# A change to a kernel

A Trainium2 kernel in Tile. Each change is traced through the code before it is run; then its result is given, and at the end why.

## The inputs

The reference program's inputs, by name, type and shape:

~~~text
x: float32 [2708, 512]
adj: int32 [2708, 2708]
L0_gnn_W_nb: float32 [512, 512]
L0_gnn_b_nb: float32 [512]
L0_gnn_W_line: float32 [512, 512]
L0_gnn_b_line: float32 [512]
L1_gnn_W_self: float32 [512, 512]
L1_gnn_b_self: float32 [512]
L1_gnn_W_nb: float32 [512, 512]
L1_gnn_b_nb: float32 [512]
L1_gnn_W_comb: float32 [1024, 512]
L1_gnn_b_comb: float32 [512]
L2_gnn_W: float32 [8, 512, 64]
L2_gnn_a: float32 [8, 128]
L3_gnn_W1: float32 [8, 512, 64]
L3_gnn_a1: float32 [8, 128]
L3_gnn_Wo: float32 [512, 512]
L3_gnn_ao: float32 [1024]
L3_gnn_lin1_w: float32 [512, 1024]
L3_gnn_lin1_b: float32 [1024]
L3_gnn_lin2_w: float32 [1024, 512]
L3_gnn_lin2_b: float32 [512]
~~~

## The kernel

This version passes the check below. Parts that the changes do not touch are left out, as marked.

~~~python
from contextlib import ExitStack, nullcontext
from itertools import chain
import concourse.bass as bass
import concourse.tile as tile
from concourse import mybir, bass_isa
from concourse.masks import make_identity
from concourse._compat import with_exitstack
F32 = mybir.dt.float32
F32R = mybir.dt.float32r
BF16 = mybir.dt.bfloat16
F8 = mybir.dt.float8e4
AF = mybir.ActivationFunctionType
OP = mybir.AluOpType
AX = mybir.AxisListType
PSUM = bass.MemoryType.PSUM
P = 128
D = 512
KD = D // P
EPS = 1e-5
ALPHA = 0.2
KEEP = 64.0
NO = -128.0
RANGE = 32.0
STEP = 2.0 ** 68
# ... lines 25 to 34 left out
):
    nc = tc.nc
    N = x.shape[0]
    NT = -(-N // P)
    FULL = N // P
    H, HO = l2_w.shape[0], l2_w.shape[2]
    HC = HO + 1
    FF = l3_lin1_w.shape[1]
    KF = FF // P
    def rows(t):
        return min(P, N - t * P)
    def bcast(vec, n):
        return bass.AP(tensor=vec.tensor, offset=vec.offset, ap=[[0, P], [1, n]])
    const = ctx.enter_context(tc.tile_pool(name="const", bufs=1))
    big = ctx.enter_context(tc.tile_pool(name="big", bufs=1))
    dram = ctx.enter_context(tc.tile_pool(name="dram", bufs=1, space=bass.MemoryType.DRAM))
    ident = const.tile([P, P], F32, name="ident")
    make_identity(nc, ident)
    identb = const.tile([P, P], BF16, name="identb")
    nc.vector.tensor_copy(identb, ident)
    G = 8
    ones = const.tile([P, P], F32, name="ones")
    nc.vector.memset(ones, 1.0)
    half = const.tile([P, 1], F32, name="half")
    nc.vector.memset(half, -0.5)
    iso = const.tile([P, NT], F32, name="iso")
    has = const.tile([P, NT], F32, name="has")
    rdeg = const.tile([P, NT], F32, name="rdeg")
    rkeep = const.tile([P, NT], F32, name="rkeep")
    dcol = const.tile([P, NT, H], F32, name="dcol")
    nc.vector.memset(dcol, 0.0)
    maskT = big.tile([P, NT, NT * P], F8, name="maskT")
    r0_dram = dram.tile([N, D], F32, name="r0_dram")
    x1_dram = dram.tile([N, D], F32, name="x1_dram")
    z1_dram = dram.tile([N, D], F32, name="z1_dram")
    x2_dram = dram.tile([N, D], F32, name="x2_dram")
    x3_dram = dram.tile([N, D], F32, name="x3_dram")
    o_dram = dram.tile([N, D], F32, name="o_dram")
    oT_dram, rc_dram = [], []
    behind = []
    def pe(ins):
        for i in ins.ins if isinstance(ins.ins, tuple) else (ins.ins,):
            if behind:
                tc.add_manual_dep(i, behind[0], mybir.DependencyInfo(
                    mybir.DependencyClass.NoSync, mybir.DependencyReason.DATA), reason="order")
            behind[:] = [i.name]
    def as_it_comes(ins):
        return ins
    def layer_norm(pool, y, n, dst, on_scalar=False):
        st = pool.tile([P, 6], F32, name="ln_st")
        nc.vector.bn_stats(st[:n], y)
        mv = pool.tile([P, 2], F32, name="ln_mv")
        nc.vector.bn_aggr(mv[:n], st[:n])
        rs = pool.tile([P, 1], F32, name="ln_rs")
        nc.vector.tensor_scalar(rs[:n], mv[:n, 1:2], EPS, None, op0=OP.add)
        nc.gpsimd.tensor_tensor(rs[:n], rs[:n], half[:n], OP.pow)
        if not on_scalar:
            nc.vector.tensor_scalar(dst, y, mv[:n, 0:1], rs[:n], op0=OP.subtract, op1=OP.mult)
            return
        nc.vector.scalar_tensor_tensor(mv[:n, 0:1], mv[:n, 0:1], -1.0, rs[:n], op0=OP.mult, op1=OP.mult)
        nc.scalar.activation(dst, y, AF.Identity, bias=mv[:n, 0:1], scale=rs[:n])
    def transposed(pool, psum, src, n, name, order=as_it_comes):
        ps = psum.tile([P, KD, P], F32, name="ps_tr")
        for k in range(KD):
            order(nc.tensor.transpose(ps[:, k, :n], src[:, k * P:(k + 1) * P], ident[:n, :n]))
        dst = pool.tile([P, KD, P], F32, name=name)
        nc.scalar.copy(dst[:, :, :n], ps[:, :, :n])
        return dst
    def transpose_weight(room, psum, dst, src):
        for ki in range(KD):
            wr = room[ki]
            nc.sync.dma_start(wr, src[ki * P:(ki + 1) * P, :])
            ps = psum.tile([P, KD, P], F32, name="ps_tr")
            for ko in range(KD):
                pe(nc.tensor.transpose(ps[:, ko, :], wr[:, ko * P:(ko + 1) * P], ident))
            nc.vector.tensor_copy(dst[:, :, ki * P:(ki + 1) * P], ps)
    fast = ctx.enter_context(ExitStack())
    ahead = fast.enter_context(tc.tile_pool(name="ahead", bufs=2))
    def weight_tile():
        return ahead.tile([P, KD, 2, D // 2 + H], F32, name="w", bufs=1)
    def weight():
        return weight_tile().rearrange("p k a c -> p (k a c)")[:, :KD * D].rearrange("p (k c) -> p k c", k=KD)
    def early(first, n, make):
        made = {}
        def get(i, **how):
            for j in range(len(made), min(i + first + 1, n)):
                made[j] = make(j, **how)
            return made[i]
        return get
    def load_weight(dst, src, queue):
        queue.dma_start(dst, src.rearrange("(k p) c -> p k c", p=P))
    def fetched(src, t, n, pool=ahead, name="rows", bufs=None):
        x_ = pool.tile([P, D], F32, name=name, bufs=bufs or (3 if pool is ahead else None))
        nc.sync.dma_start(x_[:n], src[t * P:t * P + n, :])
        return x_[:n]
    def head_weights(dst, src, k):
        return dst.rearrange("p (h o) -> p h o", h=H), src[:, k * P:(k + 1) * P, :].rearrange("h p o -> p h o")
    def one_weight(dst, src, k):
        return dst, src[k * P:(k + 1) * P, :]
    def head_vectors(a):
        return [bass.AP(tensor=a.tensor, offset=a.offset + i * HO, ap=[[0, P], [2 * HO, H], [1, HO]]) for i in range(2)]
    def one_vector(a):
        return [bass.AP(tensor=a.tensor, offset=a.offset + i * D, ap=[[0, P], [D, 1], [1, D]]) for i in range(2)]
    atts = ((l2_w, head_weights, head_vectors(l2_a), H), (l3_w1, head_weights, head_vectors(l3_a1), H),
            (l3_wo, one_weight, one_vector(l3_ao), 1))
    wa = const.tile([P, 3, KD, 2, H], F32, name="wa")
    def leaky(dst, u):
        return nc.vector.scalar_tensor_tensor(dst, u, 0.01, u, op0=OP.mult, op1=OP.max)
    with ExitStack() as phase:
        yp = phase.enter_context(tc.tile_pool(name="y", bufs=1))
        cnts = yp.tile([P, NT], F32, name="cnts")
        nc.vector.memset(cnts, 1.0)
        over = yp.tile([P, 1], BF16, name="over")
        nc.vector.memset(over, 0.5)
        gate = yp.tile([P, 1], F32, name="gate")
        nc.vector.memset(gate, -STEP / 2)
        weight2 = yp.tile([P, KD, D], F32, name="weight2")
        yH = yp.tile([P, NT, D], F32R, name="yH")
        yL = yp.tile([P, NT, D], F32R, name="yL")
        nc.gpsimd.memset(yH[:, NT - 1, :].bitcast(F32), 0.0)
        nc.gpsimd.memset(yL[:, NT - 1, :].bitcast(F32), 0.0)
        ps_tr = phase.enter_context(tc.tile_pool(name="ps_tr", bufs=2, space=PSUM))
        ps_mm = phase.enter_context(tc.tile_pool(name="ps_mm", bufs=1, space=PSUM))
        ps_a = phase.enter_context(tc.tile_pool(name="ps_a", bufs=4, space=PSUM))
        sums = lambda dtype=F32, shape=(P, D): ps_a.tile(list(shape), dtype, name="acc", tag="acc")
        sm = phase.enter_context(tc.tile_pool(name="l01", bufs=2))
        def bias(src):
            b = sm.tile([P, D], F32, name="bias", bufs=1)
            nc.scalar.dma_start(b, src)
            return b
        highs = {}
        def keep_y(t, n, pm):
            highs[t] = nc.scalar.copy(yH[:n, t, :], pm[:n])
            return nc.vector.tensor_sub(yL[:n, t, :], pm[:n], yH[:n, t, :].bitcast(F32))
        def product(xT, n, w, which, order=as_it_comes):
            pm = ps_mm.tile([P, D], F32, name=f"pm{which}")
            for k in range(KD):
                order(nc.tensor.matmul(pm[:n], xT[:, k, :n], w[:, k, :], start=(k == 0), stop=(k == KD - 1)))
            return pm
        HERE = NT - 8
        cuts = [(b, min(b + 4, NT)) for b in range(0, NT, 4)]
        cuts = cuts[-1:] + cuts[:-1]
        turns = [t for b in cuts for t in range(*b)]
        def load_mask(i, m):
            n = rows(turns[i])
            nc.gpsimd.dma_start(m[:n], adj[turns[i] * P:turns[i] * P + n, :], max_dma_last_dim=N * 2)
            return m
        def count(i, m):
            t, n = turns[i], rows(turns[i])
            nc.scalar.activation(m[:n], m[:n], AF.Sigmoid, bias=gate[:n], scale=STEP, accum_out=cnts[:n, t:t + 1])
        def place(i, m, places, part, of):
            n = rows(turns[i])
            c0, c1 = N * part // of, N * (part + 1) // of
            nc.vector.tensor_tensor_scan(places[:n, :c1 - c0], m[:n, c0:c1], over[:n].to_broadcast([n, c1 - c0]),
                                         places[:n, c0 - N * (part - 1) // of - 1:][:, :1] if part else -KEEP - 0.5,
                                         OP.add, OP.min)
            return nc.vector.tensor_mul(m[:n, c0:c1], m[:n, c0:c1], places[:n, :c1 - c0])
# ... lines 192 to 205 left out
        def rows_of(src):
            return early(2, NT, lambda t: fetched(src, t, rows(t)))
        with ExitStack() as ph:
            st = ph.enter_context(tc.tile_pool(name="l0a", bufs=1))
# ... lines 210 to 220 left out
            masks = early(1, HERE, lambda i: load_mask(i, st.tile([P, N], BF16, name="m", bufs=3)))
# ... lines 222 to 225 left out
            for t in range(NT):
# ... lines 227 to 237 left out
                if now:
                    m, places = masks(counted), st.tile([P, N // 2], BF16, name="places", bufs=1)
# ... lines 240 to 244 left out
                u = sm.tile([P, D], F32, name="u")
# ... lines 246 to 253 left out
        with ExitStack() as ph:
            st = ph.enter_context(tc.tile_pool(name="l0b", bufs=1))
            b_nb = bias(bcast(l0_b_nb, D))
            def kept(b, j):
                w = (b[1] - b[0]) * P
                kT = st.tile([P, 4 * P], F32R, name="kT", bufs=2)
                made = nc.scalar.activation(kT[:, :w], maskT[:, j, b[0] * P:b[0] * P + w], AF.Relu, scale=-1.0)
                return kT, made
            def other_masks():
                def room(i):
                    r = (ahead.tile([P, 2 * KD * (D + 2 * H)], BF16, name="w", tag="w", bufs=1) if i % 2 else
                         st.tile([P, 2 * KD * D], BF16, name="spare", tag="spare"))
                    m = r[:, :N]
                    load_mask(i, m)
                    return m, r[:, N:N + N // 4 + 1]
                got = {HERE: room(HERE)}
                for i in range(HERE, NT):
# ... lines 271 to 284 left out
                    psum = (ps_mm.tile([P, G, P], BF16, name=f"pm{k % 2}") for k in range(3))
# ... lines 286 to 290 left out
            def reciprocals(ts_):
                nc.vector.tensor_scalar(has[:, ts_], cnts[:, ts_], 0.5, None, op0=OP.is_gt)
                one = rkeep[:, ts_]
                nc.vector.tensor_scalar(one, cnts[:, ts_], KEEP, 1.0, op0=OP.min, op1=OP.max)
                nc.vector.reciprocal(one, one)
            def finish(ts_, us):
                for t in ts_:
                    n, u = rows(t), us[t]
                    r0 = fetched(r0_dram, t, n)
                    nc.vector.tensor_add(u[:n], u[:n], b_nb[:n])
                    leaky(u[:n], u[:n])
                    yield
                    nc.vector.scalar_tensor_tensor(u[:n], u[:n], has[:n, t:t + 1], r0, op0=OP.mult, op1=OP.add)
                    layer_norm(sm, u[:n], n, u[:n])
                    nc.gpsimd.dma_start(x1_dram[t * P:t * P + n, :], u[:n])
                    yield
            wnb, wself = [], weight2
            acc = sm.tile([P, D], F32, name="u")
            bias1 = sm.tile([P, D], F32, name="bias1", bufs=1)
            def weights1():
                spare = st.tile([P, KD, D], F32, name="spare", tag="spare")
                first = weight()
                nc.sync.dma_start(bias1, bcast(l1_b_comb, D))
                for i, (w_in, b_in, wc, dst) in enumerate(((l1_w_self, l1_b_self, first, wself),
                                                           (l1_w_nb, l1_b_nb, spare, None))):
                    bc = sm.tile([P, KD], F32, name="bc")
# ... lines 317 to 334 left out
                pm = ps_mm.tile([P, D], F32, name="pm1")
# ... lines 336 to 338 left out
            def vectors():
                spare = st.tile([P, KD, D], F32, name="spare", tag="spare")
                steps = [(layer, i, k) for layer in range(len(atts)) for i in range(2) for k in range(KD)]
                def load(s):
                    layer, i, k = steps[s]
                    w_src, w_view, a_srcs, heads = atts[layer]
                    ab, wr = spare[:, s // KD % 2, :], spare[:, 2 + s % 2, :]
                    if k == 0:
                        nc.sync.dma_start(ab.rearrange("p (h o) -> p h o", h=heads), a_srcs[i])
                    nc.sync.dma_start(*w_view(wr, w_src, k))
                    return ab, wr
# ... lines 350 to 360 left out
            for i, b in enumerate(cuts):
# ... lines 362 to 380 left out
                for t in ts_:
                    n = rows(t)
                    us[t] = st.tile([P, D], F32, name=f"u{t - b[0]}")
                    nc.scalar.activation(us[t][:n], pa[t][:n], AF.Copy, scale=rkeep[:n, t:t + 1])
                todo = finish(ts_, us)
            for _ in both:
                pass
            xs = rows_of(x1_dram)
            xTs = early(0, NT, lambda t: transposed(ahead, ps_tr, xs(t), rows(t), "xT"))
            for t in range(NT):
                n = rows(t)
# ... lines 392 to 397 left out
                u = sm.tile([P, D], F32, name="u")
                nc.vector.tensor_add(u[:n], pm[:n], bias1[:n])
                nc.gpsimd.dma_start(z1_dram[t * P:t * P + n, :], u[:n])
                next(todo, None)
        with ExitStack() as ph:
            st = ph.enter_context(tc.tile_pool(name="l1b", bufs=2))
            for t in range(NT):
                n = rows(t)
                x1 = fetched(x1_dram, t, n, st, "x1")
                z1 = fetched(z1_dram, t, n, st, "z1")
                pa = sums()
                for g0 in range(0, NT, G):
                    g1 = min(g0 + G, NT)
                    mf = st.tile([P, G, P], F32R, name="mf")
# ... lines 412 to 416 left out
                u = sm.tile([P, D], F32, name="u")
                nc.vector.scalar_tensor_tensor(u[:n], pa[:n], rdeg[:n, t:t + 1], z1, op0=OP.mult, op1=OP.add)
                nc.vector.scalar_tensor_tensor(u[:n], u[:n], 0.0, x1, op0=OP.max, op1=OP.add)
                layer_norm(sm, u[:n], n, u[:n])
                nc.gpsimd.dma_start(x2_dram[t * P:t * P + n, :], u[:n])
    late = fast.enter_context(tc.tile_pool(name="late", bufs=1))
    R2 = late.tile([P, NT, D], F32, name="R2")
    nc.gpsimd.memset(R2[:, NT - 1, :], 0.0)
    vcol = late.tile([P, NT + 2, H], F32, name="vcol")
    bcol = late.tile([P, NT, H], F32, name="bcol")
    parts_m = late.tile([P, NT, H, 3], BF16, name="parts_m")
    parts_c = late.tile([P, NT, H, 12], BF16, name="parts_c")
    for c in (parts_m, parts_c):
        nc.gpsimd.memset(c, 0.0)
    pairs_c = parts_c.rearrange("p t (q k) c -> p t q k c", k=2)
    pick_m = late.tile([P, 4, H], F32, name="pick_m")
    pick_c = late.tile([P, 4, 2, 2], F32, name="pick_c")
# ... lines 434 to 439 left out
    assert few <= TWIN
    nc.sync.dma_start(maskT[TWIN:TWIN + few, LAST, :N], maskT[:few, LAST, :N])
    ucol = late.tile([P, NT, H], F32, name="ucol")
    ecol = late.tile([P, NT, H], F32, name="ecol")
    for c in (ucol, ecol, vcol, bcol):
        nc.gpsimd.memset(c, 0.0)
    rcs = late.tile([P, 2, H, 12], F32, name="rcs")
    okc = const.tile([P, 4], F32, name="okc")
    nc.vector.tensor_scalar(rdeg, iso, 0.0, None, op0=OP.is_equal, op1=OP.add, accum_out=okc[:, 3:4])
    expected = float(P * NT * (2 * H + 2))
    def split(pool, dst, src):
        rest = pool.tile([P, NT, H], F32, name="rest", bufs=1)[:, :src.shape[1], :src.shape[2]]
        nc.vector.tensor_copy(dst[:, :, :, 0], src)
        nc.vector.tensor_sub(rest, src, dst[:, :, :, 0])
        nc.vector.tensor_copy(dst[:, :, :, 1], rest)
        nc.vector.tensor_sub(rest, rest, dst[:, :, :, 1])
        nc.vector.tensor_copy(dst[:, :, :, 2], rest)
    def project(name, source, layer, v_dram, cuts, turned=None, first=None):
        w_src, w_view, _, heads = atts[layer]
        w = weight_tile()
        hh = max(heads // 2, 1)
        for k in range(KD):
            for a in range(2):
                src = (w_src[4 * a:4 * a + 4, k * P:(k + 1) * P, :].rearrange("h p o -> p h o") if heads > 1 else
                       w_src[k * P:(k + 1) * P, a * D // 2:(a + 1) * D // 2].rearrange("p (h o) -> p h o", h=1))
                nc.scalar.dma_start(w[:, k, a, :D // 2].rearrange("p (h o) -> p h o", h=hh), src)
        nc.gpsimd.tensor_copy(w[:, :, :, D // 2:D // 2 + heads], wa[:, layer, :, :, :heads])
        with ExitStack() as ph:
            sm = ph.enter_context(tc.tile_pool(name=f"{name}_s", bufs=2))
            ps_tr = ph.enter_context(tc.tile_pool(name=f"{name}_ptr", bufs=2, space=PSUM))
            ps_v, ps_mm = (ph.enter_context(tc.tile_pool(name=f"{name}_{k}", bufs=2, space=PSUM))
# ... lines 471 to 473 left out
            width = max(z - a for a, z in cuts) * P
            xs = early(1, NT, lambda t: source(sm, t, rows(t)))
            xTs = early(0, NT, lambda t: transposed(ahead, ps_tr, xs(t), rows(t), "xT"))
            if turned:
                cuts_ = [(t, t + 1) for t in range(3)] + [(t, min(t + 2, NT)) for t in range(3, NT, 2)]
                parts = early(2, len(cuts_), lambda i: ready[i] if i in ready else turned(sm, *cuts_[i]))
                xTs = lambda t: parts(t if t < 3 else (t - 3) // 2 + 3)[:, :, ((t - 3) % 2 if t > 2 else 0) * P:][:, :, :P]
            vrows, bs, scaled = {}, {}, {}
            def keep_v(t):
                n = rows(t)
                a, z = next(c for c in cuts if c[0] <= t < c[1])
                if t == a:
                    vrows[a] = sm.tile([heads, width], F32, name="vrow", bufs=1)
                vrow = vrows[a]
                ps = ps_v.tile([P, P], F32, name="ps_v")
                nc.tensor.transpose(ps[:heads, :n], bs[t][:n, :heads], ident[:n, :n])
                nc.scalar.activation(vrow[:, (t - a) * P:(t - a) * P + n], ps[:heads, :n], AF.Exp, scale=ALPHA - 1.0)
                if t == z - 1:
                    cols = slice(a * P, a * P + (z - 1 - a) * P + n)
                    nc.sync.dma_start(v_dram[:, cols], vrow[:, :cols.stop - cols.start])
            for t in range(NT):
# ... lines 495 to 498 left out
                pm = [ps_mm.tile([P, D // 2 + H], F32, name=f"pm{a}") for a in range(2)]
                twice = heads > 1 and t == LAST
                if twice:
                    nc.gpsimd.memset(xT[:, :, n:TWIN], 0.0)
                    nc.gpsimd.tensor_copy(xT[:, :, TWIN:TWIN + n], xT[:, :, :n])
                elif t == LAST:
                    nc.gpsimd.memset(R2[TWIN:2 * TWIN, LAST, :], 0.0)
                m = TWIN + n if twice else n
                for k in range(KD):
# ... lines 508 to 514 left out
                b = bs[t] = sm.tile([P, H], F32, name="b")
                nc.vector.tensor_scalar(b[:n, :heads], pm[0][:n, D // 2:D // 2 + heads], -RANGE, RANGE,
                                        op0=OP.max, op1=OP.min)
                if twice:
                    for k in range(2):
                        at = slice(k * TWIN, k * TWIN + n)
                        d2 = pm[1][at, D // 2 + k:D // 2 + heads:2]
                        nc.scalar.activation(ecol[at, t, k::2], d2, AF.Exp, scale=ALPHA)
                        for i in range(2):
                            nc.scalar.activation(ucol[at, t, i::2], d2, AF.Exp, scale=1.0 - ALPHA)
                        for a in range(2):
                            view = lambda y: y.rearrange("p (h k o) -> p h k o", k=2, o=HO)[:, :, k]
                            nc.vector.tensor_mul(view(R2[at, t, a * D // 2:(a + 1) * D // 2]), view(pm[a][at, :D // 2]),
                                                 ecol[at, t, a * hh + k:(a + 1) * hh:2, None].to_broadcast([n, hh // 2, HO]))
                else:
                    nc.scalar.activation(ecol[:n, t, :heads], d, AF.Exp, scale=ALPHA)
                    nc.scalar.activation(ucol[:n, t, :heads], d, AF.Exp, scale=1.0 - ALPHA)
                with tc.issue_after(scaled[t - 1].ins) if first and t else nullcontext():
                    made = first(t) if first else None
                for a in range(0 if twice else 2):
                    to, src = R2[:n, t, a * D // 2:(a + 1) * D // 2], pm[a][:n, :D // 2]
                    if heads > 1:
                        with tc.issue_after(made.ins) if made else nullcontext():
                            scaled[t] = nc.vector.tensor_mul(to.rearrange("p (h o) -> p h o", h=hh),
                                                             src.rearrange("p (h o) -> p h o", h=hh),
                                                             ecol[:n, t, a * hh:(a + 1) * hh, None].to_broadcast([n, hh, HO]))
                    else:
                        scaled[t] = nc.scalar.activation(to, src, AF.Copy, scale=ecol[:n, t, 0:1])
                if heads > 1:
                    nc.scalar.activation(vcol[:n, t, :], b[:n, :], AF.Exp, scale=ALPHA - 1.0)
                    nc.gpsimd.tensor_scalar(bcol[:m, t, :], ucol[:m, t, :], -STEP * (1.0 + 2.0 ** -22), None,
                                            op0=OP.mult)
                a, z = next(c for c in cuts if c[0] <= t < c[1])
                if t == z - 1:
                    if heads > 1:
                        ue = sm.tile([P, NT, H], F32, name="ue", bufs=1)[:, :z - a]
# ... lines 551 to 557 left out
            sq = sm.tile([P, NT * H], F32, name="sq", bufs=1)[:, :NT * heads]
            dd = dcol[:, :, :heads]
            nc.vector.tensor_mul(sq.rearrange("p (t h) -> p t h", h=heads), dd, dd)
            nc.vector.tensor_scalar(sq, sq, RANGE * RANGE, None, op0=OP.is_le, op1=OP.add,
                                    accum_out=okc[:, layer:layer + 1])
            return scaled
    class Weights:
        def __init__(self, stack, name, blocks, v_dram):
            self.blocks, self.v_dram = blocks, v_dram
            self.W = max(self.width(b) for b in range(len(blocks)))
            self.pool = stack.enter_context(tc.tile_pool(name=f"{name}_att", bufs=2))
        def width(self, b):
            return sum(rows(t) for t in range(*self.blocks[b]))
        def load(self, b, h):
            c0, w = self.blocks[b][0] * P, self.width(b)
            v = self.pool.tile([P, self.W], F32, name="v_bc", bufs=3 if self.W > 512 else 2)
            nc.sync.dma_start(v[:, :w], self.v_dram[h, c0:c0 + w].partition_broadcast(P))
            return v
        def weights(self, b, h, j, v):
            c0, w = self.blocks[b][0] * P, self.width(b)
            e = self.pool.tile([P, self.W], F32, name="e", bufs=5 if self.W > 512 else 4)
            self.made = nc.vector.scalar_tensor_tensor(e[:, :w], v[:, :w], ucol[:, j, h:h + 1], maskT[:, j, c0:c0 + w],
                                           op0=OP.max, op1=OP.mult)
            return e
        def load_both(self, b, h0):
            c0, w = self.blocks[b][0] * P, self.width(b)
            v = weight_tile().rearrange("p k a c -> p (k a c)")
            for h, a, z in ((h0, 0, TWIN), (h0 + 1, TWIN, P)):
                nc.sync.dma_start(v[a:z, :w], self.v_dram[h, c0:c0 + w].partition_broadcast(z - a))
            return v
        def first(self, t):
            if t == NT - 8:
                self.vs = [self.load(0, h) for h in range(2)]
                self.early = []
            i = t - (NT - 6)
            if not 0 <= i < 4:
                return None
            self.early.append(self.weights(0, i % 2, i // 2, self.vs[i % 2]))
            return self.made
        def above(self, b, h, j, e):
            w = self.width(b)
            c = self.pool.tile([P, self.W], F8, name="c", bufs=11)
            nc.scalar.activation(c[:, :w], e[:, :w], AF.Sigmoid, bias=bcol[:, j, h:h + 1], scale=STEP, saturate=False)
            return c
    nb = 2
    cuts = [-((-NT * i) // nb) for i in range(nb + 1)]
    blocks = list(zip(cuts[:-1], cuts[1:]))
    for i, (a, z) in enumerate(blocks):
        oT_dram.append(dram.tile([D, (z - a) * P], F32, name=f"oT_dram{i}"))
        rc_dram.append(dram.tile([H, 12 * P], F32, name=f"rc_dram{i}"))
    def heads_attention(name, att, as_rows, meanwhile={}):
        with ExitStack() as ph:
            ps_o = ph.enter_context(tc.tile_pool(name=f"{name}_po", bufs=4, space=PSUM))
            ps_d = ph.enter_context(tc.tile_pool(name=f"{name}_pd", bufs=1, space=PSUM))
            ps_t = ph.enter_context(tc.tile_pool(name=f"{name}_pt", bufs=2, space=PSUM))
            sm = ph.enter_context(tc.tile_pool(name=f"{name}_sm", bufs=2))
            pd = [ps_d.tile([P, 512], F32, name=f"pd{i}") for i in range(2)]
            for p in pd:
                nc.vector.memset(p, 0.0)
            Q = 3 * P
            runs = [(b, h0) for b in range(len(att.blocks)) for h0 in range(0, H, 2)]
            def groups(b):
                w = att.width(b)
                return [(g, g * Q, min(g * Q + Q, w)) for g in range(4) if g * Q < w]
            def copied(p):
                dT = sm.tile([P, Q], F32, name="dT")
                nc.scalar.copy(dT, p[:, :Q])
                return dT
            def folded(dT, pick):
                m = pick.shape[1]
                ps = ps_t.tile([P, 512], F32, name="ps_t")
                for t in range(3):
                    pe(nc.tensor.matmul(ps[:, m * t:m * t + m], dT[:, t * P:(t + 1) * P], pick, start=True, stop=True))
                return ps[:, :3 * m].rearrange("p (t g c) -> p t g c", t=3, g=4)
# ... lines 632 to 634 left out
                def products(j0, j1):
                    for j in range(j0, min(j1, NT)):
                        for g, c0, c1 in groups(b):
                            pe(nc.tensor.matmul(p[32 * g:32 * g + 3 * H, :c1 - c0], parts_m[:, j].rearrange("p h i -> p (h i)"),
                                                maskT[:, j, c00 + c0:c00 + c1], start=(j == 0), stop=(j == NT - 1)))
                    if j1 >= NT:
                        got["dT"] = copied(p)
                def fold():
                    got["ps"] = folded(got["dT"], pick_m.rearrange("p g h -> p (g h)"))
                def keep():
                    nc.vector.tensor_copy(rcs[:, b].rearrange("p h (g t) -> p t g h", g=4), got["ps"])
                return [lambda i=i: products(8 * i, 8 * i + 8) for i in range(3)], fold, keep
            def divisors(b, p, pair):
                for i, j, hs, cs in pair:
                    for h, c in zip(hs, cs):
                        for g, c0, c1 in groups(b):
                            pe(nc.tensor.matmul(p[32 * g:32 * g + 12, :c1 - c0], parts_c[:, j, h, :], c[:, c0:c1],
                                                start=(i == 0 and h == hs[0]), stop=(i == NT - 1 and h == hs[1])))
            def finish(b, h0, p, pair, oT, last):
# ... lines 654 to 657 left out
                def rest():
                    divisors(b, p, pair)
                    got["dT"] = copied(p)
                def fold():
                    got["sums"] = folded(got["dT"], pick_c.rearrange("p g k q -> p (g k q)")).rearrange(
                        "p t g (k q) -> p t g k q", k=2)
                def divide():
                    sums, r = got["sums"], rcs[:, b, h0:h0 + 2, :]
                    rc = sm.tile([P, 2, 12], F32, name="rc")
                    by = rc.rearrange("p k (g t) -> p t g k", g=4)
                    nc.vector.tensor_mul(by, sums[:, :, :, :, 1],
                                         vcol[:, t0:t0 + 12, h0:h0 + 2].rearrange("p (g t) k -> p t g k", g=4))
                    nc.vector.tensor_add(by, by, sums[:, :, :, :, 0])
                    nc.vector.tensor_add(rc, rc, r)
                    nc.vector.tensor_scalar(rc, rc, 1e-30, None, op0=OP.max)
                    nc.vector.reciprocal(r, rc)
                def turn(a0):
                    ps = got[a0] = ps_t.tile([P, 512], F32, name="ps_t").rearrange("p (t c) -> p t c", c=P)
                    for t in range(a0, min(a0 + 4, nt)):
                        n = rows(t0 + t)
                        pe(nc.tensor.transpose(ps[:n, t - a0, :], oT[:, a0 // 4, (t - a0) * P:(t - a0) * P + n], ident))
                def store(a0):
                    a1, full, ps = min(a0 + 4, nt), min(t1, FULL) - t0, got[a0]
                    o = (att.pool.tile([P, att.W], F32, name="e", bufs=5)[:, :KD * P].rearrange("p (t c) -> p t c", t=KD)
                         if last else ahead.tile([P, KD, P], F32, name="xT"))
                    for n, a, z in [(P, a0, min(a1, full)), (rows(NT - 1), max(a0, full), a1)]:
                        if a >= z:
                            continue
                        nc.scalar.copy(o[:n, a - a0:z - a0], ps[:n, a - a0:z - a0])
                        r0 = (t0 + a) * P
                        rows_ = o_dram[r0:r0 + (z - a - 1) * P + n, feats]
                        if n == P:
                            nc.sync.dma_start(rows_.rearrange("(t p) c -> p t c", p=P), o[:, a - a0:z - a0])
                        else:
                            nc.sync.dma_start(rows_, o[:n, a - a0])
                def spread():
                    ps = ps_t.tile([P, 512], F32, name="ps_t")
                    pe(nc.tensor.transpose(ps[:12 * H, :P], rcs[:, b].rearrange("p h t -> p (h t)"), ident))
                    r = late.tile([P, D], F32, name="spare", bufs=2)[:12 * H, :P]
                    nc.scalar.copy(r, ps[:12 * H, :P])
                    nc.scalar.dma_start(rc_dram[b].rearrange("h (t p) -> (h t) p", p=P), r)
# ... lines 699 to 703 left out
                else:
                    nc.gpsimd.dma_start(oT_dram[b][feats, :w], oT.rearrange("p i c -> p (i c)")[:, :w])
                    if h0 == H - 2:
                        steps[8] = [spread]
# ... lines 708 to 712 left out
            for r, (b, h0) in enumerate(runs):
                w = att.width(b)
                parts = [(c, min(c + 4 * P, w)) for c in range(0, w, 4 * P)]
                hs = (h0, h0 + 1)
                vs = [att.load(b, h) for h in hs] if r else att.vs
                po = [ps_o.tile([P, 512], F32, name="po", tag="po") for _ in parts]
# ... lines 719 to 742 left out
                oT = sm.tile([P, 3, 512], F32, name="oT", bufs=1)
# ... lines 744 to 756 left out
    def elu(pool, dst, src, n, w):
        e = pool.tile([P, D], F32, name="spare", bufs=2)
        nc.vector.tensor_scalar(e[:n, :w], src, 0.0, None, op0=OP.min)
        nc.scalar.activation(e[:n, :w], e[:n, :w], AF.Exp)
        nc.vector.tensor_scalar(dst, src, 0.0, None, op0=OP.max)
        nc.vector.scalar_tensor_tensor(dst, e[:n, :w], -1.0, dst, op0=OP.add, op1=OP.add)
    def plain(sm, t, n):
        return fetched(x2_dram, t, n)
    def summed(sm, t, n):
        o, x2 = fetched(o_dram, t, n), fetched(x2_dram, t, n, late, "spare", 2)
        b = next(i for i, (a, z) in enumerate(blocks) if a <= t < z)
        by_head = o.rearrange("p (h c) -> p h c", h=H)
        nc.vector.tensor_mul(by_head, by_head, rcs[:n, b, :, t - blocks[b][0], None].to_broadcast([n, H, HO]))
        nc.vector.tensor_add(o, o, x2)
        layer_norm(late, o, n, o, on_scalar=True)
        nc.gpsimd.dma_start(x3_dram[t * P:t * P + n, :], o)
        return o
    loads, ready = [], {}
    def elu_turned(sm, t0, t1):
        if t0 < 3:
            o = ahead.tile([P, D], F32, name="rows", bufs=3).rearrange("p (k n) -> p k n", k=KD)
            rc = (ahead.tile([P, KD, P], F32, name="xT") if t0 < 2 else
                  late.tile([P, D], F32, name="spare", bufs=2).rearrange("p (k n) -> p k n", k=KD))
        else:
            o = lin[:, -KD * 1024:].rearrange("p (i k n) -> p i k n", i=4, k=KD)[:, t0 // 2 % 4]
            rc = sm.tile([P, KD, 2 * P], F32, name="rc2")
        for b, (a, z) in enumerate(blocks):
            c0, c1 = max(a, t0), min(z, t1)
            if c0 < c1:
                w = sum(rows(t) for t in range(c0, c1))
                to, cols = slice((c0 - t0) * P, (c0 - t0) * P + w), slice((c0 - a) * P, (c0 - a) * P + w)
                with tc.issue_after(loads[-1].ins) if loads else nullcontext():
                    loads.append(nc.sync.dma_start(
                        o[:, :, to], oT_dram[b].rearrange("(k p) n -> p k n", p=P)[:, :, cols]))
                for q in range(2):
                    with tc.issue_after(loads[-1].ins):
                        loads.append(nc.sync.dma_start(
                            rc[HO * q:HO * q + HO, :, to],
                            rc_dram[b].rearrange("(k q) n -> q k n", q=2)[q, :, cols].partition_broadcast(HO)))
        w = sum(rows(t) for t in range(t0, t1))
        nc.vector.tensor_mul(o[:, :, :w], o[:, :, :w], rc[:, :, :w])
        nc.scalar.activation(rc[:, :, :w], o[:, :, :w], AF.Exp)
        nc.vector.tensor_scalar(rc[:, :, :w], rc[:, :, :w], 1.0, -1.0, op0=OP.min, op1=OP.add)
        nc.vector.scalar_tensor_tensor(o[:, :, :w], o[:, :, :w], 0.0, rc[:, :, :w], op0=OP.max, op1=OP.add)
        return o
    class Last:
        def __init__(self, ph, tag, flat, pool=None):
            self.ps_l = ph.enter_context(tc.tile_pool(name=f"{tag}ps_l4", bufs=3 if pool else 2, space=PSUM))
            self.sm = sm = ph.enter_context(tc.tile_pool(name=f"{tag}sm4", bufs=2))
            self.pool = pool
            ends = (0, KD * FF, KD * FF + KF * D, KD * FF + KF * D + KD * 512)
            self.lin1, self.lin2, self.hT = (flat[:, a:b].rearrange("p (k f) -> p k f", k=k)
                                             for a, b, k in zip(ends[:-1], ends[1:], (KD, KF, KD)))
            self.b1 = sm.tile([P, KF], F32, name="b1", bufs=1)
            self.b2 = sm.tile([P, D], F32, name="b2", bufs=1)
        def load(self, behind=None):
            with tc.issue_after(behind.ins) if behind else nullcontext():
                nc.gpsimd.dma_start(self.lin1, l3_lin1_w.rearrange("(k p) f -> p k f", p=P))
                nc.gpsimd.dma_start(self.lin2, l3_lin2_w.rearrange("(k p) f -> p k f", p=P))
            with nc.allow_non_contiguous_dma(reason="1024 numbers, once"):
                nc.sync.dma_start(self.b1, l3_lin1_b.rearrange("(k p) -> p k", p=P))
            nc.sync.dma_start(self.b2, bcast(l3_lin2_b, D))
        def finish(self, sums, den, w, t0, t1):
            sm, hT = self.sm, self.hT
            rc = sm.tile([P, 512], F32, name="rc", bufs=1)
            nc.vector.reciprocal(rc[:, :w], den)
            for k in range(KD):
                nc.vector.tensor_mul(hT[:, k, :w], sums[k], rc[:, :w])
                elu(sm, hT[:, k, :w], hT[:, k, :w], P, w)
                if k % 2:
                    yield
            for c0 in range(t0, t1, 2):
                yield from self.mlp(c0, min(c0 + 2, t1), hT[:, :, (c0 - t0) * P:])
        def mlp(self, t0, t1, h):
# ... lines 831 to 834 left out
            else:
                gT = sm.tile([P, KF, 2 * P], F32, name="gT", bufs=1)
            x3s = {}
            for t in range(t0, t1):
                n = rows(t)
                x3s[t] = fetched(x3_dram, t, n, self.pool or sm)
                nc.gpsimd.tensor_add(x3s[t], x3s[t], self.b2[:n])
            for f in range(KF):
                pl = self.ps_l.tile([P, 512], F32, name="pl")
# ... lines 844 to 849 left out
            for t in range(t0, t1):
                n = rows(t)
                pl = self.ps_l.tile([P, 512], F32, name="pl")
# ... lines 853 to 857 left out
                y = (self.pool or sm).tile([P, D], F32, name="xT")
                nc.vector.tensor_add(y[:n], pl[:n], x3s[t])
                layer_norm(sm, y[:n], n, y[:n])
                (nc.sync if t1 == NT else nc.gpsimd).dma_start(out[t * P:t * P + n, :], y[:n])
                yield
    quads = [(t, min(t + 4, NT)) for t in range(0, NT, 4)]
    def last_attention(ph, att, last):
        ps_n = ph.enter_context(tc.tile_pool(name="ps_n4", bufs=1, space=PSUM))
        ps_d = ph.enter_context(tc.tile_pool(name="ps_d4", bufs=1, space=PSUM))
        todo = iter(())
        for b, (t0, t1) in enumerate(quads):
            w = att.width(b)
            v = att.load(b, 0)
            pn = [ps_n.tile([P, 512], F32, name=f"pn{k}") for k in range(KD)]
            acc = last.sm.tile([P, 512], F32, name="acc")
# ... lines 873 to 895 left out
            den = ps_d.tile([P, 512], F32, name="den")
# ... lines 897 to 905 left out
    vd = [dram.tile([heads, N], F32, name=f"v_dram{i}") for i, heads in enumerate((H, H, 1))]
# ... lines 907 to 914 left out
    lin = ph4.enter_context(tc.tile_pool(name="lin", bufs=1)).tile([P, KD * FF + KF * D + KD * 512], F32, name="lin")
    scaled = project("p4", None, 2, vd[2], quads, elu_turned)
    bad = const.tile([1, 1], mybir.dt.int32, name="bad")
    with tc.tile_pool(name="okp", bufs=1, space=PSUM) as pp, tc.tile_pool(name="oks", bufs=1) as sp:
        pk = pp.tile([P, 4], F32, name="pk")
        nc.tensor.matmul(pk, ones, okc, start=True, stop=True)
        good = sp.tile([1, 1], F32, name="good")
# ... lines 922 to 927 left out
    def general(ctx):
        gp = ctx.enter_context(tc.tile_pool(name="general", bufs=1))
        R1 = gp.tile([P, NT, H * HC], F32, name="R1")
        R2 = gp.tile([P, NT, H * HC], F32, name="R2")
        xa = R1[:, :, 0:D]
        wh = R2.rearrange("p t (h c) -> p t h c", c=HC)
        scol = gp.tile([P, NT, H], F32, name="scol")
        nc.vector.memset(scol, 0.0)
        dalpha = gp.tile([P, NT, H], F32, name="dalpha")
        dpos = gp.tile([P, NT, H], F32, name="dpos")
        dmaxc = gp.tile([P, NT, H], F32, name="dmaxc")
        dmin = gp.tile([P, H], F32, name="dmin")
        ndmin = gp.tile([P, H], F32, name="ndmin")
        nc.vector.memset(dmaxc, 0.0)
        with tc.tile_pool(name="gmask", bufs=2) as lp, tc.tile_pool(name="gps_tb", bufs=2, space=PSUM) as ps_tb:
            for t in range(NT):
                n = rows(t)
                nc.sync.dma_start(xa[:n, t, :], x2_dram[t * P:t * P + n, :])
                m = lp.tile([P, N], BF16, name="m")
# ... lines 947 to 949 left out
                for j in range(NT):
                    w = rows(j)
                    ps = ps_tb.tile([P, P], BF16, name="ps_tb")
                    nc.tensor.transpose(ps[:w, :n], m[:n, j * P:j * P + w], identb[:n, :n])
                    nc.vector.tensor_copy(maskT[:w, j, t * P:t * P + n], ps[:w, :n], saturate=False)
        def norm_and_keep(sm, t, n):
            layer_norm(sm, xa[:n, t, :], n, xa[:n, t, :])
            nc.scalar.dma_start(x3_dram[t * P:t * P + n, :], xa[:n, t, :])
        def elu_before(sm, t, n):
            elu(sm, xa[:n, t, :], xa[:n, t, :], n, D)
        def project(name, before, w_src, w_view, a_srcs, heads):
            o = D // heads
            with ExitStack() as ph:
                wp = ph.enter_context(tc.tile_pool(name=f"g{name}_w", bufs=1))
                sm = ph.enter_context(tc.tile_pool(name=f"g{name}_s", bufs=3))
                ps_tr = ph.enter_context(tc.tile_pool(name=f"g{name}_ptr", bufs=2, space=PSUM))
                ps_mm = ph.enter_context(tc.tile_pool(name=f"g{name}_pmm", bufs=2, space=PSUM))
                w = wp.tile([P, KD, D], F32, name="w")
# ... lines 968 to 970 left out
                ab = wp.tile([P, 2, D], F32, name="ab")
# ... lines 972 to 975 left out
                for t in range(NT):
# ... lines 977 to 979 left out
                    pm = ps_mm.tile([P, D], F32, name="pm")
# ... lines 981 to 986 left out
                    for i, col in enumerate((scol, dcol)):
                        pr = sm.tile([P, D], F32, name="pr")
# ... lines 989 to 991 left out
                nm = sm.tile([P, H], F32, name="nm")
# ... lines 993 to 999 left out
        class Attention:
            def __init__(self, stack, name, heads, blocks, ps_t):
                self.name, self.heads, self.blocks = name, heads, blocks
                self.W = max(sum(rows(t) for t in range(a, b)) for a, b in blocks)
                self.nt = max(b - a for a, b in blocks)
                self.ps_t = ps_t
                self.pool = stack.enter_context(tc.tile_pool(name=f"g{name}_att", bufs=2))
                self.ab_dram = dram.tile([2 * heads, N], F32, name=f"g{name}_ab")
            def width(self, b):
                return sum(rows(t) for t in range(*self.blocks[b]))
            def row_max(self, b, h):
# ... lines 1011 to 1013 left out
                acc = self.pool.tile([P, self.W], F32, name="acc")
# ... lines 1015 to 1020 left out
                for c0 in range(t0, t1, 4):
                    c1 = min(c0 + 4, t1)
                    ps = self.ps_t.tile([P, 4, P], F32, name="ps_t")
# ... lines 1024 to 1029 left out
                    if c1 > FULL:
                        n = rows(FULL)
                        nc.vector.tensor_reduce(dmaxc[:n, FULL:NT, h:h + 1], ps[:n, FULL - c0:c1 - c0, :], AX.X, OP.max)
            def ahead(self, b, h):
                if b == len(self.blocks):
                    return
                yield from self.row_max(b, h)
                if h == self.heads - 1:
                    self.shifts(b)
            def shifts(self, b):
# ... lines 1040 to 1047 left out
                z = self.pool.tile([P, self.nt, hs], F32, name="z")[:, :nt]
# ... lines 1049 to 1051 left out
                ab = self.pool.tile([P, self.nt, 2, hs], F32, name="ab")[:, :nt]
                nc.vector.scalar_tensor_tensor(ab[:, :, 1, :], s, ALPHA, z, op0=OP.mult, op1=OP.subtract)
                nc.vector.tensor_sub(z, s, z)
                q = self.pool.tile([P, self.nt, hs], F32, name="q")[:, :nt]
# ... lines 1056 to 1059 left out
                r = self.pool.tile([2 * hs, self.W], F32, name="r", bufs=1)
                for c0 in range(0, nt, 4):
                    c1 = min(c0 + 4, nt)
                    ps = self.ps_t.tile([P, 4, P], F32, name="ps_t")
# ... lines 1064 to 1069 left out
            def load_shifts(self, b, h):
                t0, _ = self.blocks[b]
                w = self.width(b)
                bc = self.pool.tile([P, 2, self.W], F32, name="bc", bufs=1)
                src = self.ab_dram.rearrange("(a h) n -> a h n", h=self.heads)[:, h, t0 * P:t0 * P + w]
                nc.sync.dma_start(bc[:, :, :w], src.partition_broadcast(P))
                return bc
            def weights(self, b, h, j, bc):
                t0, _ = self.blocks[b]
                w, n = self.width(b), rows(j)
                e1 = self.pool.tile([P, self.W], F32, name="e1")
                e2 = self.pool.tile([P, self.W], F32, name="e2", bufs=1)
                nc.scalar.activation(e2[:n, :w], bc[:n, 1, :w], AF.Identity, bias=dalpha[:n, j, h:h + 1])
                nc.vector.scalar_tensor_tensor(e1[:n, :w], bc[:n, 0, :w], dcol[:n, j, h:h + 1], e2[:n, :w],
                                               op0=OP.add, op1=OP.max)
                nc.vector.tensor_tensor(e1[:n, :w], e1[:n, :w], maskT[:n, j, t0 * P:t0 * P + w], OP.min)
                nc.scalar.activation(e1[:n, :w], e1[:n, :w], AF.Exp)
                return e1
        def heads_attention(name, add):
            with ExitStack() as ph:
                ps_t = ph.enter_context(tc.tile_pool(name=f"g{name}_pt", bufs=2, space=PSUM))
                ps_o = ph.enter_context(tc.tile_pool(name=f"g{name}_po", bufs=2, space=PSUM))
                sm = ph.enter_context(tc.tile_pool(name=f"g{name}_sm", bufs=2))
# ... lines 1093 to 1095 left out
                def main(b, h, bc, meanwhile):
# ... lines 1097 to 1099 left out
                    po = ps_o.tile([HC, 2, 512], F32, name="po")
# ... lines 1101 to 1109 left out
                    oT = sm.tile([HC, 2, 512], F32, name="oT", bufs=1)
                    for i, (c0, c1) in enumerate(halves):
                        nc.scalar.copy(oT[:, i, :c1 - c0], po[:, i, :c1 - c0])
                    for c0 in range(t0, t1, 4):
                        c1 = min(c0 + 4, t1)
                        ps = ps_t.tile([P, 4, P], F32, name="ps_t")
# ... lines 1116 to 1119 left out
                        for n, a, e_ in ((P, c0, min(c1, FULL)), (rows(NT - 1), max(c0, FULL), c1)):
# ... lines 1121 to 1124 left out
                            rc = sm.tile([P, 4, 1], F32, name="rc")
# ... lines 1126 to 1128 left out
                            if add:
                                tmp = sm.tile([P, 4, HO], F32, name="tmp")
# ... lines 1131 to 1148 left out
        with ExitStack() as ph:
            ps_t = ph.enter_context(tc.tile_pool(name="gps_t4", bufs=1, space=PSUM))
            ps_n = ph.enter_context(tc.tile_pool(name="gps_n4", bufs=1, space=PSUM))
# ... lines 1152 to 1156 left out
            for b, (t0, t1) in enumerate(quads):
                bc, meanwhile, w = att.load_shifts(b, 0), att.ahead(b + 1, 0), att.width(b)
                pn = ps_n.tile([P, KD + 1, 512], F32, name="pn")
# ... lines 1160 to 1173 left out
_INS = [
# ... lines 1175 to 1181 left out
_OUTS = [((2708, 512), "float32")]
def kernel(**inputs):
# ... lines 1184 to 1190 left out
    for name in _INS:
        a = _np.ascontiguousarray(inputs[name])
        arrays[f"in_{name}_dram"] = a
        args.append(nc.dram_tensor(f"in_{name}_dram", a.shape, _mybir.dt.from_np(a.dtype), kind="ExternalInput").ap())
    for i, (shape, dtype) in enumerate(_OUTS):
        dt = _mybir.dt.from_np(_np.dtype(dtype))
        args.append(nc.dram_tensor(f"out_{i}_dram", shape, dt, kind="ExternalOutput").ap())
# ... lines 1198 to 1203 left out
~~~

## The check

Each version is built for the chip and then run in the instruction-level simulator with its race detector on. The run must end, and the outputs must be finite and agree with the reference within bounds. A version can fail by a data race, a semaphore race, a deadlock, NaN or inf, wrong values, a read of memory that it has not written, or a refusal by the build. The simulator fills memory that was never written with NaN and refuses most reads of bytes that still belong to an earlier tile. Tile gives a tile its slot at its first write; tiles of one tag take their slots in the order in which the code first writes them, while other ready work may be reordered; a deadlock over slots is found when the kernel is built.

## Change 1, to the kernel above

~~~diff
--- before.py
+++ after.py
@@ -763,14 +763,16 @@
     def plain(sm, t, n):
         return fetched(x2_dram, t, n)
     def summed(sm, t, n):
-        o, x2 = fetched(o_dram, t, n), fetched(x2_dram, t, n, late, "spare", 2)
+        o = fetched(o_dram, t, n) if t < 2 else fetched(o_dram, t, n, sm, "o", 2)
+        x2 = fetched(x2_dram, t, n, late, "spare", 2)
         b = next(i for i, (a, z) in enumerate(blocks) if a <= t < z)
         by_head = o.rearrange("p (h c) -> p h c", h=H)
         nc.vector.tensor_mul(by_head, by_head, rcs[:n, b, :, t - blocks[b][0], None].to_broadcast([n, H, HO]))
         nc.vector.tensor_add(o, o, x2)
-        layer_norm(late, o, n, o, on_scalar=True)
-        nc.gpsimd.dma_start(x3_dram[t * P:t * P + n, :], o)
-        return o
+        x3 = o if t < 2 else ahead.tile([P, D], F32, name="rows", bufs=3)[:n]
+        layer_norm(late, o, n, x3, on_scalar=True)
+        nc.gpsimd.dma_start(x3_dram[t * P:t * P + n, :], x3)
+        return x3
     loads, ready = [], {}
     def elu_turned(sm, t0, t1):
         if t0 < 3:
~~~

### Trace

1. The diff, in order.
 - In `summed`, `o` keeps its `ahead` slot (tag `rows`) only for t < 2. Later tiles go to a new tag `o` in the caller's `sm`, two buffers of [P, 512] F32.
 - The `x2` fetch is only moved to its own line: same tag `spare`, two buffers, in `late`.
 - A new `x3` is `o` for t < 2, and otherwise an `ahead` tile `rows` with three buffers. It takes the layer norm output, feeds the `x3_dram` store and is returned.

2. Are names and shapes right? `fetched(src, t, n, pool=ahead, name="rows", bufs=None)` called with `sm, "o", 2` gives `bufs=2` and returns `x_[:n]`. `ahead.tile(...)[:n]` has the same [n, 512] shape. For t = 21, N = 2708 gives n = 20. The multiply's view `"p (h c) -> p h c"` sees 8 × 64 as before.

3. Who writes `x3` before it is read? `layer_norm(late, o, n, x3, on_scalar=True)` ends in `nc.scalar.activation(dst, y, AF.Identity, bias=mv[:n, 0:1], scale=rs[:n])`, which fills all n rows and 512 columns. The store and the transposes read exactly those rows. ScalarE reads SBUF and writes SBUF, with per-partition fp32 pointers, so the operands are legal. The in-place form becomes out-of-place, and no overlap arises.

4. Can tag `rows` deadlock? `xs = early(1, NT, ...)`: `xs(0)` makes tiles 0 and 1, `xs(1)` makes 2, `xs(10)` makes 11, and `xs(20)` makes 21. First writes in `rows` run DMA o0, DMA o1, ACT x3_2, ACT x3_3. With three slots, x3_3 needs tile 0 released, which depends on `transposed` of tile 0 and its `x3_dram` store. In code order `xs(2)` makes x3_3 after the transposes of tiles 0 and 1 were written, so no release sits behind the waiting instruction on ACT. Tag `o`: o_4 waits for the layer norm of o_2, which needs x3_2's slot, and three slots were free for tiles 0 to 2. `spare` releases x2 at the add. No cycle shows.

5. Ordering: the o_dram and x2_dram reads are unchanged and tracked by Tile. `x3_dram` is still written from the tile just normed. Later uses of `rows` in `elu_turned` share the same tag and size, 2048 bytes.

6. Does the new tag fit? It adds 2 × 2048 = 4096 bytes per partition. The limit by the Trainium skill is 224 − 16, about 208 KiB. With NT = 22, H = 8:
 - const: 512 + 256 + 512 + 4 + 352 + 704 + 768 + 16 = 3124.
 - `maskT`: 22 × 2816 = 61952.
 - `ahead`: `w` 4·2·264·4 = 8448, `rows` 6144, `xT` 4096; 18688.
 - `late`: R2 45056, vcol 768, bcol 704, parts_m 1056, parts_c 4224, picks 192, ucol and ecol 1408, rcs 768, spare 4096; 58272.
 These come to 142036.

7. Is the attention pool open during this projection? `Weights.first` calls `self.load` and `self.weights` into `self.pool`, and `project` runs `made = first(t) if first else None`. `heads_attention` uses `att.vs` for its first run, so the pool must be open while the projection runs. `blocks` is (0, 11), (11, 22), so W = 1408 and a row is 5632 bytes. `v_bc` takes 3, `e` takes 5: 45056. `c` is F8 with 11: 15488. Total 60544, sum 202580.

8. The projection's `sm`: if cuts is `blocks`, `vrow` is 1408 × 4 = 5632; `b` 64, `ue` 704, `sq` 704. That is 7104, sum 209684, which fits before the change with 3308 left. `rest` in `split` would take 704 more if its pool is this one. Adding 4096 gives 213780, which is 788 over, before layer norm scraps, padding or `rest`.

9. Correction of weight to step 8: the calls to `project` for the two head layers are left out (lines 907 to 914), so the cuts passed there are not printed. With `quads`, `vrow` would be 2048 and the total would fit. `rc_dram`, `rcs` and `oT_dram` are all built per `blocks`, which makes `blocks` likely. As a cross-check, `heads_attention` has dT 3072, rc 192 and oT 6144 in its own `sm`: 202580 + 9408 = 211988. That is just under the limit, so the budget used agrees with a kernel filled to the edge.

10. Weighing: data flow, slot order and operands close. The open point is space: 4096 bytes go into a phase with about 3 KiB free, if the whole attention pool is reserved then. A refusal for lack of SBUF is met first, at build. The forecast is a build refusal, with real doubt from the unseen call and the exact limit.

Verdict before the run: the build refuses it (chance of passing: 40 in 100).

### Result

The version was refused by the build.

~~~text
ValueError: Not enough space for pool "p3_s" with 11.625 kb per partition, max_allocated=0 in MemoryType.SB. There was 9.8125 kb per partition left
  Pool allocated at kernel.py:468
  line 1201, in kernel: kernel_body(tc, *args)
~~~

## Trying a fix

Step 8 found it, and steps 6 and 7 set the room. Pool `p3_s` needs 11.625 kb; 9.8125 kb is left. Two buffers of tag `o` account for 4 kb of that need. The repair must free at least 1.8125 kb; one buffer fewer frees 2 kb.

~~~diff
--- before.py
+++ after.py
@@ -764,5 +764,5 @@
         return fetched(x2_dram, t, n)
     def summed(sm, t, n):
-        o = fetched(o_dram, t, n) if t < 2 else fetched(o_dram, t, n, sm, "o", 2)
+        o = fetched(o_dram, t, n) if t < 2 else fetched(o_dram, t, n, sm, "o", 1)
         x2 = fetched(x2_dram, t, n, late, "spare", 2)
         b = next(i for i, (a, z) in enumerate(blocks) if a <= t < z)
~~~

The pool shrinks to 9.625 kb, 0.1875 kb below the room left. The fetch of the next `o` now waits for the layer norm of the tile before it, whose `x3` slot waits only for work written earlier, so no slot cycle appears. The doubt that remains lies in left-out lines: a further SBUF pool opened inside this phase, or an order that the refusal hid. Passing is likely. Chance of passing: 87 in 100.

The patched version passed the check.

The run confirms that the smaller pool fits and that one `o` buffer brings no slot deadlock; the patched version was not run on a chip. The patch cures the fault for the check by freeing real space. It keeps the new tag and the separate `x3`, but gives up an overlap: from t = 3, the fetch of `o` waits for the layer norm of the tile before it.

## Why change 1 failed

A pool is placed whole, every tag times its buffers, in what the pools still open leave free. Before the change `p3_s` came to 7808 bytes and had 10048, so 2240 bytes protected it. That count equals the sum of `vrow` at block width (5632), `b` (64), and `ue`, `sq` and `rest` (704 each). Two buffers for `o` overdraw the room by 1856 bytes; one leaves 192.

On a chip. The build refuses this version, so no program exists and nothing reaches a chip.

The trace in hindsight. The forecast was right. Step 8 decided it, but its margin is off: "3308 left" should be 2240, and "788 over", which the step gave as a figure before `rest` and padding, comes to 1856. It named `rest` (704) but left it out of the sum, and the total it started from omits, among others, `bad` and the layer norm tiles in `late`. Step 10's "about 3 KiB free" repeats the error, and the 211988 of step 9's cross-check starts from the same short total. Step 3's "The in-place form becomes out-of-place" holds only from t = 2; for t < 2, `x3 = o` stays in place. Step 9 rested on the unprinted `project` calls. The pool size in the message settles that doubt: it matches a block-wide `vrow` with `rest` included, whereas `quads` would give 8320 bytes, which fits.

To carry over. When a change adds a tag or a buffer to a pool, add up that pool in bytes, including tiles that helpers may allocate in it such as `rest`, against what the pools still open leave free.
